# A change to a kernel

A Trainium2 kernel in raw Bass for eight cores. Each change is traced through the code before it is run; then its result is given, and at the end why.

## The inputs

From the reference program:

~~~python
kernel_name = 'mk_recurrent_d1_jaxref_1024_4e6351'
~~~

The reference program's inputs, by name, type and shape, before any split over the cores:

~~~text
L0_attn_x: float32 [2, 8192, 1024]
L0_attn_Wq: float32 [1024, 1024]
L0_attn_bq: float32 [1024]
L0_attn_Wk: float32 [1024, 1024]
L0_attn_bk: float32 [1024]
L0_attn_Wv: float32 [1024, 1024]
L0_attn_bv: float32 [1024]
L0_attn_Wo: float32 [1024, 1024]
L0_attn_bo: float32 [1024]
L0_ffn_W_fc: float32 [4096, 1024]
L0_ffn_ln_w: float32 [4096]
L0_ffn_ln_b: float32 [4096]
L0_ffn_W_proj: float32 [1024, 4096]
~~~

## The kernel

This version passes the check below. Parts that the changes do not touch are left out, as marked.

~~~python
import numpy as np
from contextlib import ExitStack
import ml_dtypes
import concourse.bass as bass
import concourse.mybir as mybir
F32 = mybir.dt.float32
BF16 = mybir.dt.bfloat16
AF = mybir.ActivationFunctionType
ALU = mybir.AluOpType
AXX = mybir.AxisListType.X
D = 1024
HP = 8
FF = 4096
HCN = FF // 128
SEQ = 8192
NG = SEQ // 512
OWN = SEQ // 4
LAG = 4
LN_EPS = 1e-5
ABS_EPS = 1e-6
def build():
    nc = bass.Bass("TRN2", target_bir_lowering=False)
    def inp(name, shape, dt=F32):
        return nc.dram_tensor(name, shape, dt, kind="ExternalInput").ap()
    x_kv = inp("x_kv", [SEQ, D])
    Wq_p = inp("Wq_p", [D, D])
    Wk_p = inp("Wk_p", [D, D])
# ... lines 28 to 32 left out
    bo_r = inp("bo_r", [128, D])
    WfT = inp("WfT", [HCN, 128, D])
    WpT = inp("WpT", [HCN, 128, D])
    lnw_i = inp("lnw", [128, HCN])
    lnb_i = inp("lnb", [128, HCN])
    tabk = inp("tabk", [NG, 128, 4096], BF16)
    tabq = inp("tabq", [4, 128, 4096], BF16)
    ind_i = inp("ind", [128, 1024], BF16)
    mask_i = inp("mask", [128, 512], BF16)
    y = nc.dram_tensor("y", [OWN, D], F32, kind="ExternalOutput").ap()
    K_dram = nc.dram_tensor("K_dram", [HP, 128, SEQ], BF16).ap()
    V_dram = nc.dram_tensor("V_dram", [HP, 128, 64 * 192], BF16).ap()
    xn_dram = nc.dram_tensor("xn_dram", [4, 128, 4096], BF16).ap()
    z_dram = nc.dram_tensor("z_dram", [HCN, 128, OWN], F32).ap()
    wp_dram = nc.dram_tensor("wp_dram", [HCN, 128, D], BF16).ap()
    es = ExitStack()
    def sb(name, shape, dt=F32):
        return es.enter_context(nc.sbuf_tensor(name, shape, dt))
    S = nc.alloc_semaphore
# ... lines 52 to 58 left out
    bvc = sb("bvc", [128, 8])
    lnwc = sb("lnwc", [128, HCN])
    lnbc = sb("lnbc", [128, HCN])
    uacc = sb("uacc", [16, 4])
    udiag = sb("udiag", [16, 16])
# ... lines 64 to 66 left out
    thr = sb("thr", [128, 4])
    Q_sb = sb("Q_sb", [128, HP * OWN], BF16)
    psS = [es.enter_context(nc.psum_tensor(f"psS{i}", [128, 1024], F32)) for i in range(2)]
    pb = [es.enter_context(nc.psum_tensor(f"pb{i}", [128, 512], F32)) for i in range(4)]
    esA = ExitStack()
    sbA = lambda name, shape, dt=F32: esA.enter_context(nc.sbuf_tensor(name, shape, dt))
    ind_s = sbA("ind_s", [128, 1024], BF16)
    Wk_sb = sbA("Wk_sb", [128, 8 * D], BF16)
    Wv_sb = sbA("Wv_sb", [128, 8 * D], BF16)
    Wq_sb = sbA("Wq_sb", [128, 8 * D], BF16)
    xt = sbA("xt", [128, 4 * D])
    xnb = [sbA(f"xnb{i}", [128, D], BF16) for i in range(2)]
    xnT = [sbA(f"xnT{i}", [128, 8 * 512], BF16) for i in range(2)]
    xo = [sbA(f"xo{i}", [128, 8 * 512], BF16) for i in range(2)]
    tab = [sbA(f"tab{i}", [128, 4096], BF16) for i in range(2)]
    kab = [sbA(f"kab{i}", [128, 1024], BF16) for i in range(2)]
    pa = sbA("pa", [128, 1024], BF16)
    pbb = sbA("pbb", [128, 1024], BF16)
    kr = [sbA(f"kr{i}", [128, 1024], BF16) for i in range(2)]
    sq = [sbA(f"sq{i}", [128, 1024], BF16) for i in range(2)]
    Vst = [sbA(f"Vst{i}", [128, 8 * 4 * 192], BF16) for i in range(2)]
    gt = [sbA(f"gt{i}", [128, D]) for i in range(2)]
    gjunk = sbA("gjunk", [128, D], BF16)
    bst = sbA("bst", [128, 4 * 2 * 6])
    mv = [sbA(f"mv{i}", [128, 8]) for i in range(2)]
    lnv = sbA("lnv", [128, 4])
    rst = [sbA(f"rst{i}", [128, 4]) for i in range(2)]
    esA.close()
    esW = ExitStack()
    wfc = esW.enter_context(nc.sbuf_tensor("wfc", [128, HCN * D], BF16))
    acc1 = esW.enter_context(nc.sbuf_tensor("acc1", [128, D], F32))
    acc0 = esW.enter_context(nc.sbuf_tensor("acc0", [128, D], F32))
    esB = ExitStack()
    sbB = lambda name, shape, dt=F32: esB.enter_context(nc.sbuf_tensor(name, shape, dt))
    xn5 = sbB("xn5", [128, 4096], BF16)
    zst = [sbB(f"zst{i}", [128, 512]) for i in range(4)]
    wfb = [sbB(f"wfb{i}", [128, D]) for i in range(2)]
    ta = sbB("ta", [128, D], BF16)
    tb = sbB("tb", [128, D], BF16)
    wpo = [sbB(f"wpo{i}", [128, D], BF16) for i in range(2)]
    Ksb = sbB("Ksb", [128, SEQ], BF16)
    Vsb = sbB("Vsb", [128, 64 * 192], BF16)
    Pb = [sbB(f"Pb{i}", [128, 1024], BF16) for i in range(LAG + 1)]
    rs = sbB("rs", [128, 512])
    cx = sbB("cx", [128, 512])
    esB.close()
    esD = ExitStack()
    sbD = lambda name, shape, dt=F32: esD.enter_context(nc.sbuf_tensor(name, shape, dt))
    zb = [sbD(f"zb{i}", [128, D]) for i in range(3)]
    wo_sb = sbD("wo_sb", [128, 8 * D], BF16)
    bob = sbD("bob", [128, D])
    hT = [sbD(f"hT{i}", [128, HCN * 256], BF16) for i in range(2)]
    t1 = [sbD(f"t1{i}", [128, 512]) for i in range(2)]
    hsq = [sbD(f"hsq{i}", [128, D], BF16) for i in range(2)]
    hs = sbD("hs", [128, D])
    hs1 = sbD("hs1", [128, 256])
    hq1 = sbD("hq1", [128, 512])
    xf = [sbD(f"xf{i}", [128, D]) for i in range(2)]
    out = [sbD(f"out{i}", [128, D]) for i in range(2)]
    meanc = sbD("meanc", [128, 16])
    negmu = sbD("negmu", [128, 16])
    varc = sbD("varc", [128, 16])
    rstdc = sbD("rstdc", [128, 16])
    esD.close()
    esW.close()
    esW2 = ExitStack()
    wpp = esW2.enter_context(nc.sbuf_tensor("wpp", [128, HCN * D], BF16))
    esW2.close()
    s_const = S("const_by_gpsimd")
    q_const = S("q_const")
    q_wk = [S(f"q_wk{i}") for i in range(4)]
    q_wv = S("q_wv")
    q_wq = S("q_wq")
    q_x = [S(f"q_x{i}") for i in range(4)]
    s_bst = S("bn_stats_done")
    s_mv = S("mean_var_done")
    s_lnv = S("ln_of_var")
    s_rst = S("rstd_done")
    s_xn = S("x_normed")
    s_tr = S("x_transposed")
    s_xev = S("xnT_copied")
    s_xo = S("own_xnT_kept")
    q_xn = S("q_xn")
    q_tab = [S("q_tab0"), S("q_tab1")]
    s_k = S("qk_projected")
    s_kev = S("qk_copied")
    s_m = S("rope_products")
    s_rope = S("rotated")
    s_sq = S("squared")
    s_ind = S("norms_summed")
    s_uk = S("k_norms_maxed")
    s_uq = S("q_norms_maxed")
    q_ko = [S("q_ko0"), S("q_ko1")]
    s_v = S("v_projected")
    s_vev = S("v_copied")
    q_vo = [S("q_vo0"), S("q_vo1")]
    q_g = [S("q_g0"), S("q_g1")]
    s_gabs = S("gabs_summed")
    s_gd = S("gamma_dve")
    s_gp = S("gamma_pe")
    s_bd = S("bound_dve")
    s_bp = S("bound_pe")
    s_ba = S("bound_act")
    q_kv = [S(f"q_kv{i}") for i in range(4)]
    s_S = S("scores")
    s_ex = S("exps")
    s_mask = S("masked")
    s_pv = S("pv")
    s_ue = S("unit_copied")
    s_nr = S("unit_norm_steps")
    q_wf = [S("q_wf0"), S("q_wf1")]
    s_tn = S("ternary_steps")
    s_tern = S("ternary_done")
    q_wp = [S("q_wp0"), S("q_wp1")]
    q_xt = S("q_xt")
    s_f = S("fc_done")
    s_zc = S("fc_copied")
    q_z = [S(f"q_z{i}") for i in range(4)]
    q_w2 = S("q_w2")
    q_wo = S("q_wo")
    q_bo = S("q_bo")
    q_zb = [S(f"q_zb{i}") for i in range(3)]
    s_gelu = S("gelu_done")
    s_hsq = S("h_squared")
    s_ha = S("h_added")
    s_hqa = S("h2_summed")
    s_hr = S("h_sums_folded")
    s_cp = S("c_rows_pe")
    s_cc = S("c_rows_copied")
    s_st = S("h_stats_pe")
    s_sd = S("h_stats_dve")
    s_sa = S("h_stats_act")
    q_f = [S("q_f0"), S("q_f1")]
    s_pj = S("proj_done")
    s_t = S("t_steps")
    s_si = S("silu_done")
    s_wo = S("wo_done")
    s_o = S("out_steps")
    q_y = [S("q_y0"), S("q_y1")]
    KU = lambda g, p: 4 * g + 4 * (g // 4) + p
    QU = lambda s, p: 20 * s + 16 + p
    NU = 80
    NST = [16 * s + 16 for s in range(4)]
    UNITS = [(q, s) for q in range(8) for s in range(4)]
    G0 = [0]
    for q, s in UNITS:
        G0.append(G0[-1] + NST[s])
    NSTEP = G0[-1]
    STEPS = [(u, q, s, kc, max(0, kc // 4 - 4 * s)) for u, (q, s) in enumerate(UNITS) for kc in range(NST[s])]
    DIAG = [kc >= 16 * s for (u, q, s, kc, a) in STEPS]
    NDIAG = [0]
    for d in DIAG:
        NDIAG.append(NDIAG[-1] + d)
    FREE = [G for G in range(NSTEP) if not DIAG[G]]
    TILE_STEPS = [(j, i) for j in range(64) for i in range(3 if j < 32 else 6)]
    PREP = {(FREE[n] if n < 96 else FREE[96 + 3 * (n - 96)]): ji for n, ji in enumerate(TILE_STEPS)}
    FILL0, FILL1 = 64, 1184
    def slots(G):
        k = G - G0[STEPS[G][0]]
        return 0 if not FILL0 <= G < FILL1 else 6 if k == LAG else 1
    SLOTS = [slots(G) for G in range(NSTEP)]
    FILL = [8 * 4 * HCN * sum(SLOTS[:G]) // sum(SLOTS) for G in range(NSTEP + 1)]
    FDONE = [next(G for G in range(NSTEP) if FILL[G + 1] >= 8 * n + 8) for n in range(4 * HCN)]
    BLOCKS_AT = {G: [n for n in range(4 * HCN) if FDONE[n] == G] for G in set(FDONE)}
    FREE_AT = {G0[4 * q + 3] + 16 * r + 15: (q + 1, r) for q in range(7) for r in range(4)}
    tr_ps = [psS[0][:, 0:512].bitcast(BF16), psS[0][:, 512:1024].bitcast(BF16)]
    kA, kB = psS[1][:, 0:512], psS[1][:, 512:1024]
    v0, v1 = pb[0], pb[1]
    ku, qu = pb[2], pb[3]
    cA, cB = pb[0], pb[1]
    fps = [pb[2], pb[3]]
    cps = [psS[0][:, 0:512], psS[0][:, 512:1024]]
    stp, sqp = pb[0], pb[1][:, 0:512]
    wop = [psS[1][:, 0:512], psS[1][:, 512:1024]]
    def proj_over(e):
        e.wait_ge(s_ind, NU)
        e.wait_ge(s_vev, 8 * NG)
        e.wait_ge(s_xo, NG)
        e.wait_ge(s_gabs, 64)
        e.wait_ge(s_uk, 2 * NG)
        e.wait_ge(s_bd, 4)
        e.wait_ge(s_gd, 3)
        e.wait_ge(q_ko[0], 16 * 32)
        e.wait_ge(q_ko[1], 16 * 32)
        e.wait_ge(q_vo[0], 16 * 8)
        e.wait_ge(q_vo[1], 16 * 8)
        e.wait_ge(q_xn, 16 * 4)
    def attn_over(e):
        e.wait_ge(s_pv, NSTEP)
        e.wait_ge(s_nr, 12 * 32)
    def ffn1_over(e):
        e.wait_ge(s_f, 4 * HCN)
        e.wait_ge(s_zc, 4 * HCN)
        for i in range(4):
            e.wait_ge(q_z[i], 16 * HCN)
    def prep_over(e):
        e.wait_ge(s_tern, 64)
        e.wait_ge(q_wp[0], 16 * 16)
        e.wait_ge(q_wp[1], 16 * 16)
    def sync_program(e):
        def load_x(g, sub):
            if g:
                e.wait_ge(s_xn, 4 * (g - 1) + sub + 1)
            r0 = 512 * g + 128 * sub
            e.dma_start(out=xt[:, sub * D:(sub + 1) * D], in_=x_kv[r0:r0 + 128, :]).then_inc(q_x[sub], 16)
        def load_tab(t):
            s, r = divmod(t, 5)
            if t >= 2:
                e.wait_ge(s_rope, 4 * (t - 1))
            src = tabq[s] if r == 4 else tabk[4 * s + r]
            e.dma_start(out=tab[t % 2][:], in_=src).then_inc(q_tab[t % 2], 16)
        def store_k(g, p):
            n = 4 * g + p
            e.wait_ge(s_rope, KU(g, p) + 1)
            e.dma_start(out=K_dram.rearrange("(r f) p c -> f p r c", f=4)[p][:, :, g * 512:(g + 1) * 512],
                        in_=kr[n % 2][:].rearrange("p (r c) -> p r c", r=2)).then_inc(q_ko[n % 2], 16)
        for sub in range(4):
            load_x(0, sub)
        e.dma_start(out=bkc[:], in_=bk_c).then_inc(q_const, 16)
        e.dma_start(out=bqc[:], in_=bq_c).then_inc(q_const, 16)
        e.dma_start(out=ind_s[:], in_=ind_i).then_inc(q_const, 16)
        load_tab(0)
        for sub in range(4):
            load_x(1, sub)
        load_tab(1)
        e.dma_start(out=bvc[:], in_=bv_c).then_inc(q_const, 16)
        e.dma_start(out=lnwc[:], in_=lnw_i).then_inc(q_const, 16)
        e.dma_start(out=lnbc[:], in_=lnb_i).then_inc(q_const, 16)
        e.dma_start(out=masks[:], in_=mask_i).then_inc(q_const, 16)
        for g in range(NG):
            t = g + g // 4
            store_k(g, 0)
            if g + 2 < NG:
                load_x(g + 2, 0)
                load_x(g + 2, 1)
            store_k(g, 1)
            if g + 2 < NG:
                load_x(g + 2, 2)
                load_x(g + 2, 3)
            store_k(g, 2)
            store_k(g, 3)
            if t + 2 < 20:
                load_tab(t + 2)
            e.wait_ge(s_vev, 8 * (g + 1))
            e.dma_start(out=V_dram.rearrange("q p (c v) -> p q c v", v=192)[:, :, 4 * g:4 * g + 4, :],
                        in_=Vst[g % 2][:].rearrange("p (q c v) -> p q c v", q=8, c=4)).then_inc(q_vo[g % 2], 16)
            if g % 4 == 3 and t + 3 < 20:
                load_tab(t + 3)
        proj_over(e)
        def load_kv(q, r):
            e.dma_start(out=Ksb[:, 2048 * r:2048 * (r + 1)],
                        in_=K_dram[q, :, 2048 * r:2048 * (r + 1)]).then_inc(q_kv[r], 16)
            e.dma_start(out=Vsb[:, 16 * 192 * r:16 * 192 * (r + 1)],
                        in_=V_dram[q, :, 16 * 192 * r:16 * 192 * (r + 1)]).then_inc(q_kv[r], 16)
        for r in range(4):
            load_kv(0, r)
        e.dma_start(out=xn5[:], in_=xn_dram[0]).then_inc(q_xt, 16)
        for G in range(NSTEP):
            for n in BLOCKS_AT.get(G, []):
                tt, hc = divmod(n, HCN)
                e.wait_ge(s_zc, n + 1)
                e.dma_start(out=z_dram[hc, :, tt * 512:(tt + 1) * 512], in_=zst[n % 4][:]).then_inc(q_z[n % 4], 16)
                if hc == HCN - 1 and tt + 1 < 4:
                    e.wait_ge(s_f, n + 1)
                    e.dma_start(out=xn5[:], in_=xn_dram[tt + 1]).then_inc(q_xt, 16)
            if G in FREE_AT:
                e.wait_ge(s_pv, G + 1)
                load_kv(*FREE_AT[G])
        ffn1_over(e)
        prep_over(e)
        for i in range(8):
            e.dma_start(out=wpp[:].rearrange("p (c n) -> p c n", c=HCN)[:, 4 * i:4 * i + 4, :],
                        in_=wp_dram.rearrange("c p n -> p c n")[:, 4 * i:4 * i + 4, :]).then_inc(q_w2, 16)
        def load_xf(tc):
            if tc >= 2:
                e.wait_ge(s_o, 8 * (tc - 1))
            e.dma_start(out=xf[tc % 2][:], in_=x_kv[tc * 512:tc * 512 + 128, :]).then_inc(q_f[tc % 2], 16)
        attn_over(e)
        load_xf(0)
        load_xf(1)
        for tc in range(16):
            e.wait_ge(s_o, 8 * (tc + 1))
            e.dma_start(out=y[tc * 128:(tc + 1) * 128, :], in_=out[tc % 2][:]).then_inc(q_y[tc % 2], 16)
            if tc + 2 < 16:
                load_xf(tc + 2)
        e.wait_ge(q_y[0], 16 * 8)
        e.wait_ge(q_y[1], 16 * 8)
    def gpsimd_program(e):
        e.memset(identb[:], 0.0).then_inc(s_const, 1)
        e.wait_ge(s_const, 1)
        e.affine_select(out=identb[:], in_=identb[:], compare_op=ALU.not_equal, fill=1.0, base=0,
                        pattern=[[-1, 128]], channel_multiplier=1)
        e.memset(epscol[:], LN_EPS)
        e.memset(uacc[:], 0.0).then_inc(s_const, 1)
        wv = lambda w: w.rearrange("(c p) n -> p c n", p=128)
# ... lines 362 to 373 left out
        def load_g(j):
            if j >= 2:
                e.wait_ge(s_gabs, j - 1)
            src = WfT[j] if j < 32 else WpT[j - 32]
            e.dma_start(out=gt[j % 2][:], in_=src).then_inc(q_g[j % 2], 16)
        for g in range(NG):
            s, k = divmod(g, 4)
            e.wait_ge(s_xev, 4 * g + 1)
            if k == 0 and s >= 2:
                e.wait_ge(s_k, QU(s - 2, 3) + 1)
                e.wait_ge(q_xn, 16 * (s - 1))
            e.tensor_copy(out=xo[s % 2][:].rearrange("p (f t) -> p f t", f=8)[:, :, 128 * k:128 * (k + 1)],
                          in_=xnT[g % 2][:].rearrange("p (f t) -> p f t", f=8)[:, :, 0:128]).then_inc(s_xo, 1)
            if k == 3:
                e.wait_ge(s_xo, 4 * (s + 1))
                e.dma_start(out=xn_dram[s], in_=xo[s % 2][:]).then_inc(q_xn, 16)
            for j in range(4 * g, 4 * g + 4):
                load_g(j)
        proj_over(e)
        def load_w(j):
            src = WfT[j] if j < 32 else WpT[j - 32]
            e.dma_start(out=wfb[j % 2][:], in_=src).then_inc(q_wf[j % 2], 16)
        e.memset(acc1[:], 0.0)
        e.memset(acc0[:], 0.0).then_inc(s_const, 1)
        load_w(0)
        load_w(1)
        for j in range(64):
            e.wait_ge(s_tern, j + 1)
            if j >= 32:
                e.dma_start(out=wp_dram[j - 32], in_=wpo[j % 2][:]).then_inc(q_wp[j % 2], 16)
            if j + 2 < 64:
                load_w(j + 2)
        ffn1_over(e)
        prep_over(e)
        e.dma_start(out=wo_sb[:].rearrange("p (c n) -> p c n", c=8),
                    in_=Wo.rearrange("(c p) n -> p c n", p=128)).then_inc(q_wo, 16)
        e.dma_start(out=bob[:], in_=bo_r).then_inc(q_bo, 16)
        def load_z(k):
            b, i = divmod(k, 8)
            if k >= 3:
                e.wait_ge(s_gelu, k - 2)
            e.dma_start(out=zb[k % 3][:].rearrange("p (c t) -> p c t", c=4),
                        in_=z_dram.rearrange("c p t -> p c t")[:, 4 * i:4 * i + 4, 256 * b:256 * (b + 1)]
                        ).then_inc(q_zb[k % 3], 16)
        for k in range(3):
            load_z(k)
        for k in range(61):
            load_z(k + 3)
    def tensor_program(e):
        e.wait_ge(s_const, 2)
        def transpose_x(g, sub):
            w = 4 * g + sub
            e.wait_ge(s_xn, w + 1)
            if w >= 2:
                e.wait_ge(s_xev, w - 1)
            for fc in range(8):
                tr = e.transpose(tr_ps[w % 2][:, fc * 128:(fc + 1) * 128], xnb[w % 2][:, fc * 128:(fc + 1) * 128],
                                 identb[:])
            tr.then_inc(s_tr, 1)
        def project_k(g, p):
            u = KU(g, p)
            if p == 0:
                e.wait_ge(s_xev, 4 * (g + 1))
            if g == 0:
                e.wait_ge(q_wk[p], 16)
            if u:
                e.wait_ge(s_kev, 2 * (u - 1) if p == 0 and g % 4 == 0 else 2 * u)
            for ab, bank in ((0, kA), (1, kB)):
                for fc in range(8):
                    c = fc * D + 256 * p + 128 * ab
                    mm = e.matmul(bank, Wk_sb[:, c:c + 128], xnT[g % 2][:, fc * 512:(fc + 1) * 512],
                                  start=(fc == 0), stop=(fc == 7))
            mm.then_inc(s_k, 1)
        def project_q(s, p):
            u = QU(s, p)
            banks = (kA, kB) if p % 2 == 0 else (v0[:], v1[:])
            if p == 0:
                e.wait_ge(s_xo, 4 * (s + 1))
                e.wait_ge(q_wq, 16)
                e.wait_ge(s_kev, 2 * u)
            elif p == 1:
# ... lines 455 to 477 left out
        def norms(u, p, bank):
            e.wait_ge(s_sq, u + 1)
            e.matmul(bank[:], ind_s[:, 128 * p:128 * (p + 1)], sq[u % 2][:, 0:512], start=(p == 0), stop=False)
            e.matmul(bank[:], ind_s[:, 512 + 128 * p:512 + 128 * (p + 1)], sq[u % 2][:, 512:1024],
                     start=False, stop=(p == 3)).then_inc(s_ind, 1)
# ... lines 483 to 500 left out
            project_k(g, 2)
            norms(KU(g, 1), 1, ku)
            if more:
                transpose_x(g + 1, 2)
            project_v(g, 2)
            if more:
                transpose_x(g + 1, 3)
            project_k(g, 3)
            norms(KU(g, 2), 2, ku)
            project_v(g, 3)
            if g % 4 == 3:
                s = g // 4
                if s:
                    e.wait_ge(s_uq, 2 * s)
                project_q(s, 0)
                norms(KU(g, 3), 3, ku)
                project_q(s, 1)
                norms(QU(s, 0), 0, qu)
                project_q(s, 2)
                norms(QU(s, 1), 1, qu)
                project_q(s, 3)
                norms(QU(s, 2), 2, qu)
                norms(QU(s, 3), 3, qu)
        e.wait_ge(s_bd, 2)
        e.matmul(pb[2][:, 0:16], ones_f[0:16, :], udiag[:], start=True, stop=True).then_inc(s_bp, 1)
        e.wait_ge(s_gd, 1)
        e.matmul(pb[3][:, 0:2], ones_f[:], gs2[:], start=True, stop=True).then_inc(s_gp, 1)
        proj_over(e)
        def scores(G):
            u, q, s, kc, a = STEPS[G]
            if G >= 2:
                e.wait_ge(s_ex, G - 1)
            if kc % 16 == 0 and kc // 16 == s:
                e.wait_ge(q_kv[s], 32 * (q + 1))
            b = psS[G % 2]
            qc = q * OWN + s * 512
            e.matmul(b[:, 128 * a:512], Ksb[0:64, 128 * kc:128 * (kc + 1)], Q_sb[0:64, qc + 128 * a:qc + 512],
                     start=True, stop=True)
            e.matmul(b[:, 512 + 128 * a:1024], Ksb[64:128, 128 * kc:128 * (kc + 1)],
                     Q_sb[64:128, qc + 128 * a:qc + 512], start=True, stop=True,
                     tile_position=(64, 0)).then_inc(s_S, 1)
        def weigh(G):
            u, q, s, kc, a = STEPS[G]
            if DIAG[G]:
                e.wait_ge(s_mask, NDIAG[G + 1])
            else:
                e.wait_ge(s_ex, G + 1)
            first, last = kc == 0, kc == NST[s] - 1
            if first and u:
                e.wait_ge(s_ue, u)
            P = Pb[G % (LAG + 1)]
            e.matmul(cA[:, 128 * a:512], Vsb[:, 192 * kc:192 * kc + 128], P[:, 128 * a:512], start=first, stop=last)
            e.matmul(cB[:, 128 * a:512], Vsb[:, 192 * kc + 64:192 * kc + 192], P[:, 512 + 128 * a:1024],
                     start=first, stop=last).then_inc(s_pv, 1)
        def ffn_in(k):
            n, fc = divmod(k, 8)
            tt, hc = divmod(n, HCN)
            if fc == 0:
                if hc == 0:
                    e.wait_ge(q_xt, 16 * (tt + 1))
                if tt == 0:
                    e.wait_ge(s_tern, hc + 1)
                if n >= 2:
                    e.wait_ge(s_zc, n - 1)
            mm = e.matmul(fps[n % 2][:], wfc[:, hc * D + fc * 128:hc * D + (fc + 1) * 128],
                          xn5[:, fc * 512:(fc + 1) * 512], start=(fc == 0), stop=(fc == 7))
            if fc == 7:
                mm.then_inc(s_f, 1)
        for G in range(NSTEP + LAG):
            if G < NSTEP:
                scores(G)
                for k in range(FILL[G], FILL[G + 1]):
                    ffn_in(k)
            if G >= LAG:
# ... lines 575 to 577 left out
        for i, a in enumerate((acc1, acc1, acc0, acc0)):
            if i >= 2:
                e.wait_ge(s_cc, i - 1)
            e.matmul(cps[i % 2], ones_f[:], a[:, 512 * (i % 2):512 * (i % 2) + 512],
                     start=True, stop=True).then_inc(s_cp, 1)
        def out_proj(k):
            tc, half = divmod(k, 2)
# ... lines 585 to 590 left out
            for cc in range(8):
                mm = e.matmul(wop[half], Q_sb[:, cc * OWN + tc * 128:cc * OWN + (tc + 1) * 128],
                              wo_sb[:, cc * D + half * 512:cc * D + (half + 1) * 512],
                              start=(cc == 0), stop=(cc == 7))
            mm.then_inc(s_wo, 1)
        def ffn_out(k):
            tc, half = divmod(k, 2)
            b = tc // 2
            if k == 0:
                e.wait_ge(q_w2, 16 * 8)
                e.wait_ge(s_zc, 4 * HCN)
            if k >= 2:
                e.wait_ge(s_t, 2 * k - 3)
            for hc in range(HCN):
                if k % 4 == 0 and hc % 4 == 0:
                    if k == 0 and hc:
                        sum_squares(hc // 4 - 1)
                    e.wait_ge(s_gelu, 8 * b + hc // 4 + 1)
                c = hc * 256 + (tc % 2) * 128
                mm = e.matmul(fps[half][:], hT[b % 2][:, c:c + 128],
                              wpp[:, hc * D + half * 512:hc * D + (half + 1) * 512],
                              start=(hc == 0), stop=(hc == HCN - 1))
            mm.then_inc(s_pj, 1)
        def sum_squares(k):
            i = k % 8
            e.wait_ge(s_hsq, k + 1)
            if i == 0 and k:
                e.wait_ge(s_hr, 2 * (k // 8))
            e.matmul(sqp, ones_b[:], hsq[k % 2][:, 0:512], start=(i == 0), stop=False)
            e.matmul(sqp, ones_b[:], hsq[k % 2][:, 512:1024], start=False, stop=(i == 7)).then_inc(s_hqa, 1)
        def stats(b):
# ... lines 622 to 626 left out
            for t in range(2):
                c = 2 * b + t
                e.matmul(stp[:, c:c + 1], hs1[:, 128 * t:128 * (t + 1)], ones_f[:, 0:1], start=True, stop=True)
                e.matmul(stp[:, 16 + c:17 + c], hq1[:, 128 * t:128 * (t + 1)], ones_f[:, 0:1],
                         start=True, stop=False)
                mm = e.matmul(stp[:, 16 + c:17 + c], hq1[:, 256 + 128 * t:256 + 128 * (t + 1)], ones_f[:, 0:1],
                              start=False, stop=True)
            mm.then_inc(s_st, 1)
        out_proj(0)
# ... lines 636 to 648 left out
    def scalar_program(e):
        e.wait_ge(s_const, 2)
        def rstd(g):
            e.wait_ge(s_mv, 4 * (g + 1))
            if g:
                e.wait_ge(s_rst, g)
            if g >= 2:
                e.wait_ge(s_xn, 4 * (g - 1))
            e.activation(out=lnv[:], in_=mv[g % 2][:].rearrange("p (s k) -> p s k", k=2)[:, :, 1], func=AF.Ln,
                         bias=epscol[:]).then_inc(s_lnv, 1)
            e.wait_ge(s_lnv, g + 1)
            e.activation(out=rst[g % 2][:], in_=lnv[:], func=AF.Exp, scale=-0.5).then_inc(s_rst, 1)
        def copy_x(g, sub):
            w = 4 * g + sub
            e.wait_ge(s_tr, w + 1)
            if sub == 0 and g >= 2:
                e.wait_ge(s_xo, g - 1)
            e.copy(out=xnT[g % 2][:].rearrange("p (f t) -> p f t", f=8)[:, :, sub * 128:(sub + 1) * 128],
                   in_=tr_ps[w % 2].rearrange("p (f t) -> p f t", f=8)).then_inc(s_xev, 1)
        def copy_qk(u, p, banks, bias):
            e.wait_ge(s_k, u + 1)
            if u >= 2:
                e.wait_ge(s_m, u - 1)
            for ab in range(2):
                e.activation(out=kab[u % 2][:, 512 * ab:512 * (ab + 1)], in_=banks[ab], func=AF.Identity,
                             bias=bias[:, 2 * p + ab:2 * p + ab + 1]).then_inc(s_kev, 1)
        def copy_v(g, sub):
            v = 4 * g + sub
            e.wait_ge(s_v, v + 1)
            if sub == 0 and g >= 2:
                e.wait_ge(q_vo[g % 2], 16 * (g // 2))
            for half, bank in ((0, v0), (1, v1)):
                dst = Vst[g % 2][:].rearrange("p (q c k d) -> p q c k d", q=8, c=4, k=3)
                e.copy(out=dst[:, 4 * half:4 * half + 4, sub, 0:3:2, :],
                       in_=bank[:].rearrange("p (q k d) -> p q k d", q=4, k=2)).then_inc(s_vev, 1)
        def gabs(j):
            e.wait_ge(q_g[j % 2], 16 * (j // 2 + 1))
            if j:
                e.wait_ge(s_gabs, j)
            e.activation(out=gjunk[:], in_=gt[j % 2][:], func=AF.Abs, accum_out=gsum[:, j:j + 1]).then_inc(s_gabs, 1)
        rstd(0)
        for sub in range(4):
# ... lines 691 to 703 left out
            copy_v(g, 1)
            if more:
                copy_x(g + 1, 1)
            gabs(4 * g + 1)
            copy_qk(KU(g, 2), 2, (kA, kB), bkc)
            if more:
                copy_x(g + 1, 2)
            copy_v(g, 2)
            if more:
                copy_x(g + 1, 3)
            gabs(4 * g + 2)
            copy_qk(KU(g, 3), 3, (kA, kB), bkc)
            copy_v(g, 3)
            gabs(4 * g + 3)
            if g % 4 == 3:
                for p in range(4):
                    copy_qk(QU(g // 4, p), p, (kA, kB) if p % 2 == 0 else (v0[:], v1[:]), bqc)
        e.wait_ge(s_bd, 3)
        e.activation(out=bias8[:], in_=bias8[:], func=AF.Ln).then_inc(s_ba, 1)
        e.wait_ge(s_ba, 1)
        e.activation(out=bias8[:], in_=bias8[:], func=AF.Exp, scale=0.5).then_inc(s_ba, 1)
        proj_over(e)
        for G in range(NSTEP):
            u, q, s, kc, a = STEPS[G]
            e.wait_ge(s_S, G + 1)
            if G > LAG:
                e.wait_ge(s_pv, G - LAG)
            e.activation(out=Pb[G % (LAG + 1)][:].rearrange("p (h t) -> p h t", h=2)[:, :, 128 * a:512],
                         in_=psS[G % 2][:].rearrange("p (h t) -> p h t", h=2)[:, :, 128 * a:512],
                         func=AF.Exp, scale=0.125, bias=bias8[:, q:q + 1]).then_inc(s_ex, 1)
        def gelu(k):
            b, i = divmod(k, 8)
            h = hT[b % 2][:, 1024 * i:1024 * (i + 1)]
            e.wait_ge(q_zb[k % 3], 16 * (k // 3 + 1))
            if i == 0 and b >= 2:
                e.wait_ge(s_pj, 4 * (b - 1))
                e.wait_ge(s_ha, 8 * (b - 1))
            e.activation(out=h, in_=zb[k % 3][:], func=AF.Gelu).then_inc(s_gelu, 1)
            if k == 0:
                e.wait_ge(s_pv, NSTEP)
            if k >= 2:
                e.wait_ge(s_hqa, k - 1)
            e.wait_ge(s_gelu, k + 1)
            e.activation(out=hsq[k % 2][:], in_=h, func=AF.Square).then_inc(s_hsq, 1)
        def rstd_h(b):
            e.wait_ge(s_sd, 4 * (b + 1))
            e.activation(out=varc[:, 2 * b:2 * b + 2], in_=varc[:, 2 * b:2 * b + 2], func=AF.Ln,
                         bias=epscol[:]).then_inc(s_sa, 1)
            e.wait_ge(s_sa, 2 * b + 1)
            e.activation(out=rstdc[:, 2 * b:2 * b + 2], in_=varc[:, 2 * b:2 * b + 2], func=AF.Exp,
                         scale=-0.5).then_inc(s_sa, 1)
        def gate(k):
            tc, half = divmod(k, 2)
            e.wait_ge(s_t, 2 * k + 2)
            if half == 0 and tc >= 2:
                e.wait_ge(q_y[tc % 2], 16 * (tc // 2))
            e.activation(out=out[tc % 2][:, 512 * half:512 * (half + 1)], in_=t1[k % 2][:], func=AF.Tanh,
                         scale=0.5).then_inc(s_si, 1)
        for k in range(8):
            gelu(k)
        e.wait_ge(s_nr, 12 * 32)
        for b in range(8):
            more = b + 1 < 8
            if more:
                gelu(8 * b + 8)
                gelu(8 * b + 9)
            rstd_h(b)
            if more:
                gelu(8 * b + 10)
                gelu(8 * b + 11)
            gate(4 * b)
# ... lines 775 to 783 left out
    def vector_program(e):
# ... lines 785 to 801 left out
        def normalise(g, sub):
            w = 4 * g + sub
            e.wait_ge(s_rst, g + 1)
            if w >= 2:
                e.wait_ge(s_tr, w - 1)
            e.tensor_scalar(out=xnb[w % 2][:], in0=xt[:, sub * D:(sub + 1) * D], scalar1=mv[g % 2][:, 2 * sub:2 * sub + 1],
                            scalar2=rst[g % 2][:, sub:sub + 1], op0=ALU.subtract, op1=ALU.mult).then_inc(s_xn, 1)
# ... lines 809 to 828 left out
        def rotate_k(g, p):
            n = 4 * g + p
            if n >= 2:
                e.wait_ge(q_ko[n % 2], 16 * (n // 2))
            rotate(KU(g, p), p, g + g // 4, kr[n % 2][:].rearrange("p (k t) -> p k t", k=2))
        def rotate_q(s, p):
            rotate(QU(s, p), p, 5 * s + 4,
                   Q_sb[:].rearrange("p (k f t) -> p f k t", k=2, f=4)[:, p, :, s * 512:(s + 1) * 512])
        def max_k(g):
            e.wait_ge(s_ind, KU(g, 3) + 1)
            e.reduce_max(uacc[:, 2:3], ku[0:16, :], axis=AXX).then_inc(s_uk, 1)
            e.wait_ge(s_uk, 2 * g + 1)
            e.tensor_max(uacc[:, 0:1], uacc[:, 0:1], uacc[:, 2:3]).then_inc(s_uk, 1)
        def max_q(s):
            e.wait_ge(s_ind, QU(s, 3) + 1)
            e.reduce_max(uacc[:, 3:4], qu[0:16, :], axis=AXX).then_inc(s_uq, 1)
            e.wait_ge(s_uq, 2 * s + 1)
            e.tensor_max(uacc[:, 1:2], uacc[:, 1:2], uacc[:, 3:4]).then_inc(s_uq, 1)
# ... lines 847 to 856 left out
            if more:
                normalise(g + 1, 0)
                normalise(g + 1, 1)
            rotate_k(g, 1)
            if more:
                normalise(g + 1, 2)
                normalise(g + 1, 3)
            rotate_k(g, 2)
            rotate_k(g, 3)
            if g % 4 == 3:
                s = g // 4
                rotate_q(s, 0)
                max_k(g)
                for p in range(1, 4):
                    rotate_q(s, p)
                max_q(s)
        e.wait_ge(s_uk, 2 * NG)
        e.wait_ge(s_uq, 8)
        e.tensor_mul(uacc[:, 2:3], uacc[:, 0:1], uacc[:, 1:2]).then_inc(s_bd, 1)
        e.wait_ge(s_bd, 1)
        e.tensor_scalar_mul(udiag[:], identb[0:16, 0:16], uacc[:, 2:3]).then_inc(s_bd, 1)
        e.wait_ge(s_gabs, 64)
        e.reduce_sum(gs2[:], gsum[:].rearrange("p (w j) -> p w j", w=2), axis=AXX).then_inc(s_gd, 1)
        e.wait_ge(s_bp, 1)
        e.reduce_max(bias8[:], pb[2][:, 0:16].rearrange("p (q h) -> p q h", h=2), axis=AXX).then_inc(s_bd, 1)
        e.wait_ge(s_gp, 1)
        e.tensor_scalar(out=thr[:, 0:2], in0=pb[3][:, 0:2], scalar1=0.5 / (D * FF), scalar2=0.5 * ABS_EPS,
                        op0=ALU.mult, op1=ALU.add).then_inc(s_gd, 1)
        e.wait_ge(s_gd, 2)
        e.tensor_scalar_mul(thr[:, 2:4], thr[:, 0:2], -1.0).then_inc(s_gd, 1)
        e.wait_ge(s_ba, 2)
        e.tensor_scalar_mul(bias8[:], bias8[:], -0.125).then_inc(s_bd, 1)
        proj_over(e)
        def ternary(j, i):
            w, b = j // 32, j % 2
            hc = j % 32
            n = 2 * j if w == 0 else 64 + 5 * hc
            if i == 0:
                e.wait_ge(q_wf[b], 16 * (j // 2 + 1))
                if j:
                    e.wait_ge(s_tern, j)
                e.tensor_scalar(out=ta[:], in0=wfb[b][:], scalar1=thr[:, w:w + 1], scalar2=None,
                                op0=ALU.is_gt).then_inc(s_tn, 1)
            elif i == 1:
                e.tensor_scalar(out=tb[:], in0=wfb[b][:], scalar1=thr[:, 2 + w:3 + w], scalar2=None,
                                op0=ALU.is_lt).then_inc(s_tn, 1)
            elif i == 2 and w == 0:
                e.wait_ge(s_tn, n + 2)
                e.tensor_sub(wfc[:, hc * D:(hc + 1) * D], ta[:], tb[:]).then_inc(s_tern, 1)
            elif i == 2:
                e.wait_ge(s_tn, n + 2)
                e.tensor_sub(ta[:], ta[:], tb[:]).then_inc(s_tn, 1)
            elif i == 3:
                if hc == 0:
                    e.wait_ge(s_const, 4)
                if hc >= 2:
                    e.wait_ge(q_wp[b], 16 * (hc // 2))
                e.wait_ge(s_tn, n + 3)
                e.tensor_scalar_mul(wpo[b][:], ta[:], lnwc[:, hc:hc + 1]).then_inc(s_tn, 1)
            elif i == 4:
                e.wait_ge(s_tn, n + 3)
                e.scalar_tensor_tensor(out=acc0[:], in0=ta[:], scalar=lnbc[:, hc:hc + 1], in1=acc0[:],
                                       op0=ALU.mult, op1=ALU.add).then_inc(s_tn, 1)
            else:
                e.wait_ge(s_tn, n + 4)
                e.tensor_add(acc1[:], acc1[:], wpo[b][:]).then_inc(s_tern, 1)
        def unit_copy(u):
            e.wait_ge(s_pv, G0[u + 1])
            if u:
                e.wait_ge(s_nr, 12 * u)
            e.tensor_copy(out=rs[0:64, :], in_=cA[64:128, :])
            e.tensor_copy(out=rs[64:128, :], in_=cB[0:64, :])
            e.tensor_copy(out=cx[0:64, :], in_=cA[0:64, :])
            e.tensor_copy(out=cx[64:128, :], in_=cB[64:128, :]).then_inc(s_ue, 1)
        def unit_norm(u, i):
            q, s = UNITS[u]
            k, step = divmod(i, 3)
            c = slice(128 * k, 128 * (k + 1))
            qc = q * OWN + s * 512 + 128 * k
            if step == 0:
                e.wait_ge(s_ue, u + 1)
                e.reciprocal(out=rs[:, c], in_=rs[:, c]).then_inc(s_nr, 1)
            elif step == 1:
                e.wait_ge(s_nr, 12 * u + i)
                e.tensor_mul(cx[:, c], cx[:, c], rs[:, c]).then_inc(s_nr, 1)
            else:
                e.wait_ge(s_nr, 12 * u + i)
                e.tensor_scalar_add(Q_sb[:, qc:qc + 128], cx[:, c], bvc[:, q:q + 1]).then_inc(s_nr, 1)
        def ffn_copy(n):
            e.wait_ge(s_f, n + 1)
            if n >= 4:
                e.wait_ge(q_z[n % 4], 16 * (n // 4))
            e.tensor_copy(out=zst[n % 4][:], in_=fps[n % 2][:]).then_inc(s_zc, 1)
        for G in range(NSTEP):
            u, q, s, kc, a = STEPS[G]
            k = G - G0[u]
            for n in BLOCKS_AT.get(G, []):
                ffn_copy(n)
            if u and k == LAG - 1:
                unit_copy(u - 1)
            if DIAG[G]:
                e.wait_ge(s_ex, G + 1)
                P = Pb[G % (LAG + 1)][:].rearrange("p (h t) -> p h t", h=2)[:, :, 128 * a:128 * (a + 1)]
                i = kc % 4
                m = masks[:, 128 * i:128 * (i + 1)].rearrange("p (h t) -> p h t", h=1).broadcast_to([128, 2, 128])
                e.tensor_mul(P, P, m).then_inc(s_mask, 1)
            if u and LAG <= k < LAG + 12:
                unit_norm(u - 1, k - LAG)
            if G in PREP:
                ternary(*PREP[G])
        unit_copy(31)
        for i in range(12):
            unit_norm(31, i)
        for i, d in enumerate((acc1, acc1, acc0, acc0)):
            e.wait_ge(s_cp, i + 1)
            e.tensor_copy(out=d[:, 512 * (i % 2):512 * (i % 2) + 512], in_=cps[i % 2]).then_inc(s_cc, 1)
        e.wait_ge(q_bo, 16)
        def add_h(k):
            b, i = divmod(k, 8)
            h = hT[b % 2][:, 1024 * i:1024 * (i + 1)]
            e.wait_ge(s_gelu, k + 1)
            if i == 0:
                if b:
                    e.wait_ge(s_hr, 2 * b)
                e.tensor_copy(out=hs[:], in_=h).then_inc(s_ha, 1)
            else:
                e.wait_ge(s_ha, k)
                e.tensor_add(hs[:], hs[:], h).then_inc(s_ha, 1)
        def fold(b):
            e.wait_ge(s_ha, 8 * (b + 1))
            if b:
                e.wait_ge(s_st, b)
            e.reduce_sum(hs1[:], hs[:].rearrange("p (c t) -> p t c", c=4), axis=AXX).then_inc(s_hr, 1)
            e.wait_ge(s_hqa, 8 * (b + 1))
            e.tensor_copy(out=hq1[:], in_=sqp).then_inc(s_hr, 1)
        def h_stats(b):
            c = slice(2 * b, 2 * b + 2)
            e.wait_ge(s_st, b + 1)
            e.tensor_scalar_mul(meanc[:, c], stp[:, 2 * b:2 * b + 2], 1.0 / FF).then_inc(s_sd, 1)
            e.wait_ge(s_sd, 4 * b + 1)
            e.tensor_scalar_mul(negmu[:, c], meanc[:, c], -1.0).then_inc(s_sd, 1)
            e.tensor_mul(meanc[:, c], meanc[:, c], meanc[:, c]).then_inc(s_sd, 1)
            e.wait_ge(s_sd, 4 * b + 3)
            e.scalar_tensor_tensor(out=varc[:, c], in0=stp[:, 16 + 2 * b:18 + 2 * b], scalar=1.0 / (128 * FF),
                                   in1=meanc[:, c], op0=ALU.mult, op1=ALU.subtract).then_inc(s_sd, 1)
        def gate_in(k):
# ... lines 1003 to 1008 left out
            if k >= 2:
                e.wait_ge(s_o, 4 * (k - 1))
            e.scalar_tensor_tensor(out=t[:], in0=acc1[:, c], scalar=negmu[:, tc:tc + 1], in1=fps[half][:],
                                   op0=ALU.mult, op1=ALU.add).then_inc(s_t, 1)
            e.wait_ge(s_t, 2 * k + 1)
# ... lines 1014 to 1068 left out
BF = ml_dtypes.bfloat16
def kv_rows(m):
    rows = []
    for g in range(NG):
        for t in [m] + [i for i in range(4) if i != m]:
            rows.append(np.arange((4 * g + t) * 128, (4 * g + t + 1) * 128))
    return np.concatenate(rows)
def own_rows(m):
    return np.concatenate([np.arange((4 * g + m) * 128, (4 * g + m + 1) * 128) for g in range(NG)])
def eo_perm():
    i = np.arange(D // 2).reshape(4, 1, 128)
    return np.concatenate([2 * i, 2 * i + 1], axis=1).reshape(D)
def rope_tables(pos):
    i = np.arange(D // 2, dtype=np.float32)
    fc = np.power(np.float32(10000.0), -2.0 * i / np.float32(D)).astype(np.float32)
    n = len(pos) // 512
    ang = pos.astype(np.float32)[None, :] * fc[:, None]
    cs = np.stack([np.cos(ang), np.sin(ang)], axis=0).reshape(2, 4, 128, n, 512)
    return np.ascontiguousarray(cs.transpose(3, 2, 1, 0, 4)).reshape(n, 128, 4096).astype(BF)
def prep_core(inp, c):
# ... lines 1089 to 1102 left out
    return {
# ... lines 1104 to 1111 left out
        "bo_r": np.ascontiguousarray(np.broadcast_to(f("L0_attn_bo"), (128, D))),
        "WfT": np.ascontiguousarray(Wf.reshape(HCN, 128, 8, 128).transpose(0, 3, 2, 1)).reshape(HCN, 128, D),
        "WpT": np.ascontiguousarray(Wp.T).reshape(HCN, 128, D),
        "lnw": np.ascontiguousarray(f("L0_ffn_ln_w").reshape(HCN, 128).T),
        "lnb": np.ascontiguousarray(f("L0_ffn_ln_b").reshape(HCN, 128).T),
        "tabk": rope_tables(rows),
        "tabq": rope_tables(own_rows(m)),
# ... lines 1119 to 1121 left out
_CACHE = {}
def _get_nc():
    if "nc" not in _CACHE:
        _CACHE["nc"] = build()
    return _CACHE["nc"]
def kernel(**inputs):
    from concourse.bass_utils import run_bass_kernel_spmd
    nc = _get_nc()
    in_maps = [prep_core(inputs, c) for c in range(8)]
    res = run_bass_kernel_spmd(nc, in_maps, core_ids=list(range(8)))
    out = np.zeros((2, SEQ, D), np.float32)
    for c in range(8):
        b, m = divmod(c, 4)
        out[b][own_rows(m)] = res.results[c]["y"]
    return out
~~~

## The check

Each version is built for the chip and then run in the instruction-level simulator with its race detector on. The run must end, and the outputs must be finite and agree with the reference within bounds. A version can fail by a data race, a semaphore race, a deadlock, NaN or inf, wrong values, a read of memory that it has not written, or a refusal by the build. The simulator fills memory that was never written with NaN and refuses most reads of bytes that still belong to an earlier tile. The race detector takes semaphore waits and drains, with what follows from them, as order. Queue order serves between TensorE's matmuls and transposes, except in the row-tile case below; on another engine it does not order a compute instruction's write after an earlier compute instruction's read, whatever the distance. It also counts as data races, when nothing orders them, two engines on one PSUM bank and 32-partition quadrant, reads included; two matmuls from different row tiles of one tiling mode into one bank and quadrant; and two Pool instructions in which different Q7 cores both read or both write the same 16 partitions, the cores being counted from each operand's start partition. A wait on an engine's compute instruction covers its earlier compute instructions. Most reads of SBUF or PSUM bytes last written under another tensor's name are refused, padding included.

## Change 1, to the kernel above

~~~diff
--- before.py
+++ after.py
@@ -99,12 +99,12 @@
     esB = ExitStack()
     sbB = lambda name, shape, dt=F32: esB.enter_context(nc.sbuf_tensor(name, shape, dt))
     xn5 = sbB("xn5", [128, 4096], BF16)
-    zst = [sbB(f"zst{i}", [128, 512]) for i in range(4)]
+    zst = [sbB(f"zst{i}", [128, 512]) for i in range(2)]
     wfb = [sbB(f"wfb{i}", [128, D]) for i in range(2)]
     ta = sbB("ta", [128, D], BF16)
     tb = sbB("tb", [128, D], BF16)
     wpo = [sbB(f"wpo{i}", [128, D], BF16) for i in range(2)]
-    Ksb = sbB("Ksb", [128, SEQ], BF16)
+    Kz = [sbB(f"Kz{i}", [128, SEQ], BF16) for i in range(2)]
     Vsb = sbB("Vsb", [128, 64 * 192], BF16)
     Pb = [sbB(f"Pb{i}", [128, 1024], BF16) for i in range(LAG + 1)]
     rs = sbB("rs", [128, 512])
@@ -172,6 +172,7 @@
     s_ex = S("exps")
     s_mask = S("masked")
     s_pv = S("pv")
+    s_kz = S("key_zeros")
     s_ue = S("unit_copied")
     s_nr = S("unit_norm_steps")
     q_wf = [S("q_wf0"), S("q_wf1")]
@@ -181,7 +182,7 @@
     q_xt = S("q_xt")
     s_f = S("fc_done")
     s_zc = S("fc_copied")
-    q_z = [S(f"q_z{i}") for i in range(4)]
+    q_z = [S(f"q_z{i}") for i in range(2)]
     q_w2 = S("q_w2")
     q_wo = S("q_wo")
     q_bo = S("q_bo")
@@ -257,8 +258,8 @@
     def ffn1_over(e):
         e.wait_ge(s_f, 4 * HCN)
         e.wait_ge(s_zc, 4 * HCN)
-        for i in range(4):
-            e.wait_ge(q_z[i], 16 * HCN)
+        for i in range(2):
+            e.wait_ge(q_z[i], 16 * 4 * HCN // 2)
     def prep_over(e):
         e.wait_ge(s_tern, 64)
         e.wait_ge(q_wp[0], 16 * 16)
@@ -314,8 +315,9 @@
                 load_tab(t + 3)
         proj_over(e)
         def load_kv(q, r):
-            e.dma_start(out=Ksb[:, 2048 * r:2048 * (r + 1)],
-                        in_=K_dram[q, :, 2048 * r:2048 * (r + 1)]).then_inc(q_kv[r], 16)
+            for h in range(2):
+                e.dma_start(out=Kz[h][64 * h:64 * h + 64, 2048 * r:2048 * (r + 1)],
+                            in_=K_dram[q, 64 * h:64 * h + 64, 2048 * r:2048 * (r + 1)]).then_inc(q_kv[r], 16)
             e.dma_start(out=Vsb[:, 16 * 192 * r:16 * 192 * (r + 1)],
                         in_=V_dram[q, :, 16 * 192 * r:16 * 192 * (r + 1)]).then_inc(q_kv[r], 16)
         for r in range(4):
@@ -325,7 +327,7 @@
             for n in BLOCKS_AT.get(G, []):
                 tt, hc = divmod(n, HCN)
                 e.wait_ge(s_zc, n + 1)
-                e.dma_start(out=z_dram[hc, :, tt * 512:(tt + 1) * 512], in_=zst[n % 4][:]).then_inc(q_z[n % 4], 16)
+                e.dma_start(out=z_dram[hc, :, tt * 512:(tt + 1) * 512], in_=zst[n % 2][:]).then_inc(q_z[n % 2], 16)
                 if hc == HCN - 1 and tt + 1 < 4:
                     e.wait_ge(s_f, n + 1)
                     e.dma_start(out=xn5[:], in_=xn_dram[tt + 1]).then_inc(q_xt, 16)
@@ -531,14 +533,15 @@
             if G >= 2:
                 e.wait_ge(s_ex, G - 1)
             if kc % 16 == 0 and kc // 16 == s:
-                e.wait_ge(q_kv[s], 32 * (q + 1))
+                e.wait_ge(q_kv[s], 48 * (q + 1))
+                if q == 0:
+                    e.wait_ge(s_kz, 2 * (s + 1))
             b = psS[G % 2]
             qc = q * OWN + s * 512
-            e.matmul(b[:, 128 * a:512], Ksb[0:64, 128 * kc:128 * (kc + 1)], Q_sb[0:64, qc + 128 * a:qc + 512],
-                     start=True, stop=True)
-            e.matmul(b[:, 512 + 128 * a:1024], Ksb[64:128, 128 * kc:128 * (kc + 1)],
-                     Q_sb[64:128, qc + 128 * a:qc + 512], start=True, stop=True,
-                     tile_position=(64, 0)).then_inc(s_S, 1)
+            rq = Q_sb[:, qc + 128 * a:qc + 512]
+            e.matmul(b[:, 128 * a:512], Kz[0][:, 128 * kc:128 * (kc + 1)], rq, start=True, stop=True)
+            e.matmul(b[:, 512 + 128 * a:1024], Kz[1][:, 128 * kc:128 * (kc + 1)], rq,
+                     start=True, stop=True).then_inc(s_S, 1)
         def weigh(G):
             u, q, s, kc, a = STEPS[G]
             if DIAG[G]:
@@ -887,6 +890,9 @@
         e.wait_ge(s_ba, 2)
         e.tensor_scalar_mul(bias8[:], bias8[:], -0.125).then_inc(s_bd, 1)
         proj_over(e)
+        for r in range(4):
+            for h in range(2):
+                e.memset(Kz[h][64 - 64 * h:128 - 64 * h, 2048 * r:2048 * (r + 1)], 0.0).then_inc(s_kz, 1)
         def ternary(j, i):
             w, b = j // 32, j % 2
             hc = j % 32
@@ -944,9 +950,9 @@
                 e.tensor_scalar_add(Q_sb[:, qc:qc + 128], cx[:, c], bvc[:, q:q + 1]).then_inc(s_nr, 1)
         def ffn_copy(n):
             e.wait_ge(s_f, n + 1)
-            if n >= 4:
-                e.wait_ge(q_z[n % 4], 16 * (n // 4))
-            e.tensor_copy(out=zst[n % 4][:], in_=fps[n % 2][:]).then_inc(s_zc, 1)
+            if n >= 2:
+                e.wait_ge(q_z[n % 2], 16 * (n // 2))
+            e.tensor_copy(out=zst[n % 2][:], in_=fps[n % 2][:]).then_inc(s_zc, 1)
         for G in range(NSTEP):
             u, q, s, kc, a = STEPS[G]
             k = G - G0[u]
~~~

### Trace

**1. Hunks in order.**
- `zst` goes from 4 to 2 buffers of 2 KiB per partition. `Ksb` (16 KiB) becomes `Kz[0]` and `Kz[1]`, 16 KiB each.
- `s_kz` is new, and `q_z` goes from 4 semaphores to 2.
- `ffn1_over` waits on two `q_z` at 16·128/2 = 1024.
- `load_kv` issues two half-partition K loads plus V, so `q_kv[r]` gains 48 per head.
- The z store uses `n % 2`.
- `scores` waits for 48·(q+1), and for `s_kz` at q = 0. It contracts over 128 partitions with `Kz[h]` and the whole of `Q_sb`.
- The vector program gains eight memsets.
- `ffn_copy` uses `n % 2`.

**2. z ring.** Copies n = 0 and 1 wait for nothing. Copy 2 waits for `q_z[0] >= 16`, which is store 0. Copy 67 waits for `q_z[1] >= 528`, which is the 33 odd stores 1 to 65. Copy 127 waits for 1008, which is 63 odd stores. A store of one parity cannot be in flight together with its successor, since copy n waits for store n-2 and store n waits for `s_zc >= n + 1`. The counts are unambiguous, and the final 1024 is 64 stores each.

**3. Can the shorter ring lock up?** The sync queue can stand at `e.wait_ge(s_pv, G + 1)` in a FREE_AT step, holding back later z stores. That weigh is issued at TensorE iteration G+4. A block takes 8 matmuls, and the fill rate is below one per slot, so blocks come about ten steps apart, closer only around a six-slot step. Copy n needs store n-2, and two blocks span more than four steps. Stores due at or before that G precede the wait in the sync program. No cycle forms.

**4. K loads and zeros.** For q = 0, r = 0 the loads write `Kz[0][0:64, 0:2048]` and `Kz[1][64:128, 0:2048]`. The memsets write `Kz[0][64:128]` and `Kz[1][0:64]` over the same columns. These are disjoint partitions, so DMA and VectorE need no order between them. The first reads at kc = 0 wait for `q_kv[0] >= 48` and `s_kz >= 2`; kc = 16 in s = 1 waits for `s_kz >= 4`; s = 3 waits for 8. Later heads reload only the data halves, so the zeros stay. Each element has a writer under the name `Kz` before its first read at that stage.

**5. Head reload counts.** `load_kv(q + 1, r)` follows the `s_pv` wait at step `G0[4q+3] + 16r + 15`, after the last score on that quarter for head q. The waits for 48·(q+1) were met before the next increments. At q = 7 the target is 384, which is 8 heads of 48. This holds.

**6. Matmul operands.** Both stationary operands are [128, 128] and the moving one is at most [128, 512], all bf16 starting at partition 0. Each output sits in its own bank of `psS[G % 2]`. The zero halves remove the other head's Q rows, which are finite, so each sum is the intended head's score. `tile_position` is gone from both, and both stationary operands start at partition 0 with 128 rows, so no row tiles are mixed.

**7. Space.** From the base of `esW`, in KiB: wfc 64, acc1 4, acc0 4 = 72. Phase B: xn5 8, zst 4, wfb 8, ta 2, tb 2, wpo 4, Kz 32, Vsb 24, Pb 10, rs 2, cx 2 = 98. That makes 170, and `Q_sb` adds 32, giving 202 KiB = 206,848 bytes. The Trainium skill gives about 208 KiB usable, which leaves about 6,000 bytes for the constants. The printed ones are small (bvc 32, lnwc 128, lnbc 128, uacc 16, udiag 64, thr 16), but some declarations are left out, so the total cannot be closed. Names seen in use (identb, ones_f, ones_b, masks, gsum and others) suggest under 3 KiB. A refusal looks unlikely.

**8. Aliasing with phase A.** Phase B now reaches 170 KiB, over the tail of phase A (gt, gjunk, bst, mv, lnv, rst). Writers of phase B pass `proj_over`, which holds `s_gabs >= 64` and `s_ind >= NU`; the latter implies that normalisation finished. This closes.

**9. Aliasing with phase D.** `esB.close()` precedes `esD`, so both start at the same offset. Phase D in KiB: zb 0–12, wo_sb 12–28, bob 28–32, hT 32–64. Phase B formerly had xn5 0–8, zst 8–16, wfb 16–24, ta and tb 24–28, wpo 28–32, Ksb from 32. Now zst is 8–12, wfb 12–20, ta and tb 20–24, wpo 24–28, and `Kz[0]` starts at 28. So `bob` covers the first 4 KiB of `Kz[0]`, columns 0 to 2047: exactly key chunks kc = 0 to 15.

**10. Is the `bob` load ordered after the last read of those columns?** The Pool queue runs `ffn1_over(e)`, `prep_over(e)`, the `wo_sb` load, then `e.dma_start(out=bob[:], in_=bo_r)`. There is no `attn_over` there. `prep_over` depends on tile steps: 768 free steps exist, the last of 288 tile steps uses FREE[669], which is G = 1101. `ffn1_over` depends on fill work that ends before FILL1 = 1184, plus its copies and stores. NSTEP is 8·160 = 1280.

The last unit, q = 7 and s = 3, runs G = 1216 to 1279 and reads `Kz[0][:, 0:2048]` at G = 1216 to 1231. Nothing in either wait list covers those scores. TensorE's side has no wait on `q_bo` before them either; `q_bo` is awaited by VectorE after its attention loop.

**11. Consequence.** A DMA write into `Kz[0]`, columns 0 to 2047, is unordered with TensorE reads of the same bytes. If the DMA lands first, the scores also read bytes written under the name `bob`, which would count as reading another tensor's data; the lack of order exists on every schedule.

**12. Remaining phase D writers.** zb (0–12) covers xn5 and zst, closed by `ffn1_over`. wo_sb (12–28) covers wfb, ta, tb and wpo, closed by `prep_over`. `gelu(0)` writes hT at 32 KiB, inside `Kz[0]`, but ScalarE gets there after `s_S` reached 1280, so the scores have finished. The sync loads of `xf` follow `attn_over`.

**13. Forecast.** The z ring, key zeros and counts hold. Shrinking `zst` by 4 KiB moved `Kz[0]` under `bob`, whose load does not wait for attention to end. A data race is expected between that DMA and the scores from G = 1216. A foreign-data read is the alternative label, and a space refusal is a smaller risk.

Verdict before the run: it fails with a data race (chance of passing: 4 in 100).

### Result

The version failed with a data race.

~~~text
RaceCondition: Single-core race (core 0)
READ(Kz0) without proper synchronization with prior op WRITE(bob) that updates q_bo to 16, but this READ only waited on q_bo >= 0. The prior op is SDMA packets on SWDGE queue 0 (qPoolDynamic) engines 0,1,2,3,4,5,6,7,8,9,10,11,12,13,14,15 (#171 on engine 0).
Prior Instruction I-25800 :  PL DMACopy out=[dt.float32@bob_set:[[1024, 128], [1, 1024]]] in=[dt.float32@bo_r_set:[[1024, 128], [1, 1024]]] queue=qPoolDynamic mode=Copy oob_is_err=True cce_op=AluOpType.bypass single_packet=False ant_dge_precooked=False  update:S[q_bo]+=16
Current Instruction I-12783 :  PE Matmult out=[dt.float32@psS0_set:[[1024, 128], [1, 512]]] in=[dt.bfloat16@Q_sb_set+15872:[[16384, 128], [1, 512]], dt.bfloat16@Kz0_set:[[8192, 128], [1, 128]]] start_tensor_calc=True stop_tensor_calc=True tile_size=(128, 128) tile_position=(0, 0) 
~~~

## Trying a fix

Steps 9 to 11 found this fault: `WRITE(bob)`, I-25800 on `qPoolDynamic`, is unordered with the score matmul I-12783 on `Kz0`, whose `Q_sb` offset 15872 is 7·2048 + 3·512, so G = 1216. The Pool queue must wait for all 1280 scores before the `bob` load.

~~~diff
--- before.py
+++ after.py
@@ -410,4 +410,5 @@
         e.dma_start(out=wo_sb[:].rearrange("p (c n) -> p c n", c=8),
                     in_=Wo.rearrange("(c p) n -> p c n", p=128)).then_inc(q_wo, 16)
+        e.wait_ge(s_S, NSTEP)
         e.dma_start(out=bob[:], in_=bo_r).then_inc(q_bo, 16)
         def load_z(k):
~~~

The second score matmul of each step raises `s_S`, so 1280 covers every read of `Kz[0]`, and through them the loads and memsets. The scores need nothing issued later by Pool, and `gelu(0)` already follows them, so no cycle forms. The shifted `hT`, `hs`, `xf`, `out` and `meanc` overlaps appear covered by `s_pv`, `s_nr` and `s_ha`. A hidden fault in left-out lines is the remaining risk, and it is small. Chance of passing: 90 in 100.

The patched version passed the check.

The run confirms that the Pool wait orders the `bob` load after the scores and that no fault hid behind it; it was not run on a chip. The cause's "must wait for all 1280 scores" is too strong: `Kz[0]` columns 0 to 2047 are last read at G = 1231, so 1232 would do. The wait also holds back the first three `load_z` calls; they touch only bytes of `xn5` and `zst`, so it and the `bob` load could stand after them.

## Why change 1 failed

Tensors placed in turn at one base share bytes, so a later phase's writer must be ordered after the last use of whatever it lands on. Before the change `bob` covered `wpo` exactly (28–32 KiB), whose stores `prep_over` awaits. The Trainium skill's architecture page calls unsynchronised access to the same memory a real hazard. On a chip (not run) keys could be replaced by bias bytes before or during those scores.

The trace in hindsight. The forecast was right. Step 9 decided it by recomputing both layouts, and step 10 by showing that neither wait list reaches the scores from G = 1216; both hold. Two steps are loosely worded: in step 2 copies 0 and 1 wait for no store, yet still for `s_f`, and in step 6 only the second matmul had carried `tile_position`. Step 7 guessed "under 3 KiB" for declarations left out; the runs settle that space sufficed, though not that figure. Step 11's foreign-data read was not the first report. Step 12 named no second fault, and the patched version showed none.

To carry over. When a buffer is resized, added or removed in one of two phases that share a base address, recompute the byte ranges of both phases and check that each later-phase writer is ordered after the last uses, reads and writes alike, of whatever it now lands on.
